# A change to a kernel

A Trainium2 kernel in raw Bass. Each change is traced through the code before it is run; then its result is given, and at the end why.

## The inputs

From the reference program:

~~~python
kernel_name = 'mk_adj_resnorm_d2_adj_r2_10c3be'
~~~

The reference program's inputs, by name, type and shape:

~~~text
x: float32 [128, 64, 384]
adj: float32 [128, 64, 64]
L0_gnn_Wq: float32 [384, 384]
L0_gnn_bq: float32 [384]
L0_gnn_Wk: float32 [384, 384]
L0_gnn_bk: float32 [384]
L0_gnn_Wv: float32 [384, 384]
L0_gnn_bv: float32 [384]
L0_gnn_beta: float32 []
L1_gnn_Wl: float32 [2, 384, 384]
L1_gnn_bl: float32 [2, 384]
L1_gnn_Ws: float32 [2, 384, 384]
L1_gnn_bs: float32 [2, 384]
L1_gnn_Wr: float32 [2, 384, 384]
L1_gnn_br: float32 [2, 384]
L1_gnn_ln_w: float32 [2, 384]
L1_gnn_ln_b: float32 [2, 384]
~~~

## The kernel

This version passes the check below. Parts that the changes do not touch are left out, as marked.

~~~python
from contextlib import ExitStack
import concourse.bass as bass
from concourse import mybir
F32 = mybir.dt.float32
F32R = mybir.dt.float32r
ALU = mybir.AluOpType
ACT = mybir.ActivationFunctionType
AX_X = mybir.AxisListType.X
B, N, D, H = 128, 64, 384, 12
HD = D // H
P = 128
KC = D // P
GRAPHS = P // N
T = 2
TOK = T * P
UNITS = B * N // TOK
ROWG = P // HD
HC = H // ROWG
PAIRS = H // 2
# ... lines 20 to 22 left out
MW = D + 2
# ... lines 24 to 28 left out
SCALE_DI = float(D) ** -0.5
EPS_OUTER, EPS_INNER, EPS_SUM = 1e-5, 1e-12, 1e-10
EARLY, MID, LATE, FINAL = 2, 1, 0, -1
LEFT, RIGHT, SELF = 0, 1, 2
W_V, W_Q, W_K, W_LATE = 0, 1, 2, 3
class Step:
    def __init__(self, s):
        self.s = s
    def has(self, stage):
        return 0 <= self.s + stage < UNITS
    def unit(self, stage):
# ... lines 40 to 45 stand in the diff
    def dma_count(self, stage):
        value = 16 * ((self.s + stage) // 2 + 1)
        return value if value > 0 else None
    def count_pair(self, stage):
# ... lines 50 to 55 left out
def need(eng, sem, value):
    if value is not None:
        eng.wait_ge(sem, value)
def steps(emit):
    for s in range(-STAGES_BEFORE, UNITS + STAGES_AFTER):
        emit(Step(s))
def resnorm_kernel(nc, x, xT, adj, adjT, w, w_qk, cols, bv, vectors, out):
    ctx = ExitStack()
    with ctx:
        def sb(name, shape, dt=F32):
            return ctx.enter_context(nc.sbuf_tensor(name, shape, dt))
        def sem(name):
            return ctx.enter_context(nc.semaphore(name))
        w_hi = sb("w_hi", [P, NW, KC, D], F32R)
        w_lo = sb("w_lo", [P, NW, KC, D], F32R)
        kT = sb("kT", [P, KC, TOK])
        ident = sb("ident", [P, P])
        hlr = sb("hlr", [P, T, 2, MPAD])
        rows = sb("rows", [P, 9, D])
        x_in = sb("x_in", [P, 2, T, D])
        xT_in = sb("xT_in", [P, 2, KC, TOK])
        adj_in = sb("adj_in", [P, 2, T + 1, N])
        adjT_in = sb("adjT_in", [P, 2, T + 1, P])
        adj_side = sb("adj_side", [P, 2, T + 1, 2, P])
        adj_diag = sb("adj_diag", [P, 2, T + 1, N])
        v_halves = sb("v_halves", [P, T, GRAPHS, H * VW])
        xT_hi = sb("xT_hi", [P, KC, TOK], F32R)
        xT_lo = sb("xT_lo", [P, KC, TOK], F32R)
# ... lines 84 to 90 stand in the diff
        e_di = sb("e_di", [P, T, 2, N])
        aT = sb("aT", [P, T, 2, P])
# ... lines 93 to 101 stand in the diff
        RAW_OF = {W_V: 2}
        qk_raw = late[:, 0:2 * KC * D].rearrange("p (m n k c) -> p m n k c", m=KC, n=2, k=KC)
        w_raw = [late[:, r * KC * D:(r + 1) * KC * D].rearrange("p (k d) -> p k d", k=KC)
                 for r in range(RAW)]
        columns = sb("columns", [P, 4 * KC + 1])
        bq_col, bk_col, g0_col, b0_col = (columns[:, i * KC:(i + 1) * KC] for i in range(4))
        beta_col = columns[:, 4 * KC:4 * KC + 1]
        diag_sel = sb("diag_sel", [P, N])
        minus_half = sb("minus_half", [P, T])
# ... lines 111 to 113 left out
        v_stage = sb("v_stage", [P, T, H, VW])
        score_mask = sb("score_mask", [P, T, N])
        score_add = sb("score_add", [P, T, N])
        row_max = sb("row_max", [P, T * H])
        r_sum = sb("r_sum", [P, T, H])
        u_max, u_bias = sb("u_max", [P, T]), sb("u_bias", [P, T])
        z_di = sb("z_di", [P, T])
        diag_junk = sb("diag_junk", [P, T, N])
        diag, dz, den, den_sq = sb("diag", [P, T]), sb("dz", [P, T]), sb("den", [P, 2, T]), sb("den_sq", [P, 2, T])
        def norm_tiles(name):
            return (sb(f"{name}_six", [P, T, 6]), sb(f"{name}_mv", [P, T, 2]), sb(f"{name}_var", [P, T]),
                    sb(f"{name}_rstd", [P, T]), sb(f"{name}_shift", [P, T]))
        ln0_six, ln0_mv, ln0_var, ln0_rstd, ln0_shift = norm_tiles("ln0")
        ln1_six, ln1_mv, ln1_var, ln1_rstd, ln1_shift = norm_tiles("ln1")
        ln2_six, ln2_mv, ln2_var, ln2_rstd, ln2_shift = norm_tiles("ln2")
        ln3_six, ln3_mv, ln3_var, ln3_rstd, ln3_shift = norm_tiles("ln3")
        bank = [ctx.enter_context(nc.psum_tensor(f"bank{i}", [P, BANK], F32)) for i in range(8)]
# ... lines 131 to 145 left out
        CTX_BANKS = [[bank[5], bank[4]], [bank[6], bank[7]]]
# ... lines 147 to 167 left out
        ln0_stats, ln0_aggr, ln0_eps, ln0_rs, ln0_sh = (
            sem(n) for n in ("ln0_stats", "ln0_aggr", "ln0_eps", "ln0_rs", "ln0_sh"))
# ... lines 170 to 180 left out
        ln1_den, ln1_stats, ln1_aggr, ln1_eps, ln1_rs, ln1_sh = (
            sem(n) for n in ("ln1_den", "ln1_stats", "ln1_aggr", "ln1_eps", "ln1_rs", "ln1_sh"))
        ln3_den, ln3_stats, ln3_aggr, ln3_eps, ln3_rs = (
            sem(n) for n in ("ln3_den", "ln3_stats", "ln3_aggr", "ln3_eps", "ln3_rs"))
        z_ready = sem("z_ready")
        f_scaled, f_shifted, sum_ready = sem("f_scaled"), sem("f_shifted"), sem("sum_ready")
# ... lines 187 to 192 stand in the diff
            return FIRST_QK_BANKS[unit][m] if unit < 2 else QK_BANKS[m]
        def h_bank(unit, t):
            return FIRST_H_BANKS[t] if unit == 0 else H_BANKS[t]
        def pT_bank(unit, n):
# ... lines 197 to 201 left out
        def _(sp):
            def load_xT(st, ahead):
                need(sp, xlo_ready, st.count(ahead - 2, 1, 1))
                slot = st.slot(ahead)
                sp.dma_start(xT_in[:, slot], xT[st.unit(ahead)]).then_inc(xT_loaded[slot], 16)
            def load_x(st, ahead):
                slot = st.slot(ahead)
                need(sp, x_added, st.count(ahead - 2, 2, 2))
                sp.dma_start(x_in[:, slot], x[st.unit(ahead)]).then_inc(x_loaded[slot], 16)
                load_adj(st.unit(ahead))
            def load_adj(unit):
                slot = unit % 2
                sp.dma_start(adj_in[:, slot], adj[unit]).then_inc(adj_loaded[slot], 16)
                for g in range(GRAPHS):
                    half = slice(g * N, (g + 1) * N)
                    sp.dma_start(adjT_in[half, slot, :, half], adjT[unit, half]).then_inc(adjT_loaded[slot], 16)
            def raw_weight(n):
                if n in (3, 4):
                    sp.wait_ge(wqk_hi_set, 2 * KC)
                    sp.wait_ge(wqk_lo_set, 2 * KC)
                elif n == 5:
                    sp.wait_ge(wv_hi_set, KC)
                    sp.wait_ge(wv_lo_set, KC)
                else:
                    sp.wait_ge(w_hi_set, n - 5)
                    sp.wait_ge(w_lo_set, n - 5)
                sp.dma_start(w_raw[n % RAW], w[n]).then_inc(raw_in[n % RAW], 16)
            def move_v(st, stage):
                need(sp, v_staged, st.count(stage, 2, 2))
                need(sp, o_scaled, st.count(stage - 1, 2, 2))
                for g in range(GRAPHS):
                    for half in range(2):
                        src = v_stage[g * N:(g + 1) * N, :, half * PAIRS:(half + 1) * PAIRS, :]
                        dst = v_halves[half * N:(half + 1) * N, :, g, half * PAIRS * VW:(half + 1) * PAIRS * VW]
                        sp.dma_start(dst, src.rearrange("p t h d -> p t (h d)")).then_inc(v_moved, 16)
            sp.dma_start(xT_in[:, 0], xT[0]).then_inc(xT_loaded[0], 16)
            for m in range(KC):
                sp.dma_start(qk_raw[:, m], w_qk[m]).then_inc(qk_raw_in[m], 16)
                if m == 0:
                    sp.dma_start(columns[:, :], cols).then_inc(cols_in, 16)
            sp.dma_start(w_raw[RAW_OF[W_V]], w[W_V]).then_inc(raw_in[RAW_OF[W_V]], 16)
            sp.wait_ge(tiles_cleared, 4)
            def begin(st):
                load_adj(0)
                load_xT(st, EARLY + 1)
                sp.dma_start(bv_row, bv.partition_broadcast(P)).then_inc(bv_in, 16)
                raw_weight(3)
                raw_weight(4)
                sp.dma_start(x_in[:, 0], x[0]).then_inc(x_loaded[0], 16)
                raw_weight(5)
            def second(st):
                load_adj(1)
                sp.dma_start(x_in[:, 1], x[1]).then_inc(x_loaded[1], 16)
                move_v(st, MID)
                sp.dma_start(rows[:, 1:9, :].rearrange("p r d -> p (r d)"), vectors.partition_broadcast(P)
# ... lines 257 to 262 left out
            def step(st):
# ... lines 264 to 269 left out
                if st.has(EARLY + 1):
                    load_xT(st, EARLY + 1)
                if st.has(MID + 1):
# ... lines 273 to 279 stand in the diff
            sp.wait_ge(y_stored, 16 * UNITS)
        @block.tensor
        def _(pe):
            def product(o, pairs, first=True, final=True):
                last = len(pairs) - 1
                for n, ((l_hi, l_lo), (r_hi, r_lo)) in enumerate(pairs):
                    nc.tensor.matmul(o, l_hi, r_hi, start=first and n == 0, stop=False)
# ... lines 287 to 289 left out
            def weight(n, kc, lo=0, hi=D):
                return w_hi[:, n, kc, lo:hi], w_lo[:, n, kc, lo:hi]
            def x_tiles(unit):
                return (x0_hi, x0_lo) if unit == 0 else (xT_hi, xT_lo)
            def project_v(st, stage):
# ... lines 295 to 301 left out
                for t in range(T):
                    tok = slice(t * P, (t + 1) * P)
                    for kc in range(KC):
                        if unit == 0 and t == 0:
                            pe.wait_ge(wv_hi_set, kc + 1)
                            pe.wait_ge(wv_lo_set, kc + 1)
                        done = product(v_banks(unit)[t][:, 0:D], [((hi[:, kc, tok], lo[:, kc, tok]), weight(W_V, kc))],
                                       first=kc == 0, final=kc == KC - 1)
# ... lines 310 to 347 left out
            def transpose_probs(st):
# ... lines 349 to 355 left out
                for t in range(T):
                    need(pe, p_ready, st.count(MID, 2, t + 1))
                    for j in range(PAIRS):
                        n = t * PAIRS + j
                        m, r = j // 2, j % 2
                        done = nc.tensor.transpose(pT_bank(unit, n // 4)[:, (n % 4) * P:(n % 4 + 1) * P],
                                                   probs[:, t, m, r].rearrange("p s k -> p (s k)"), ident[:, :])
                        if n % 4 == 3:
                            done.then_inc(pT_psum, 1)
            def attend(st):
                need(pe, v_moved, st.count(MID, 64, 64))
                for t in range(T):
                    need(pe, pT_ready, st.count(MID, 3, 2 + t))
                    o = O_BANKS[t][:, 0:H * VW].rearrange("p (h d) -> p h d", h=H)
# ... lines 370 to 377 left out
            def transpose_h(st):
                if st.has(EARLY):
                    need(pe, qk_ready, st.count(EARLY, 6, 6))
                need(pe, pT_ready, st.count(MID, 3, 3))
                for t in range(T):
# ... lines 383 to 389 stand in the diff
                need(pe, z_ready, st.count(LATE, 2, 2))
                for kc in range(KC):
                    for t in range(T):
                        at = (kc % 2) * TOK + t * P
                        done = nc.tensor.transpose(HT_BANKS[kc // 2][:, at:at + P],
                                                   c0[:, t, kc * P:(kc + 1) * P], ident[:, :])
                    if kc != 0:
                        done.then_inc(hT_psum, 1)
            def gram(st, l):
                if l == 0:
                    need(pe, self_ready, st.count(LATE, 4, 0))
                for t in range(T):
                    need(pe, hT_ready, st.count(LATE, 5, t + 1 if l == 0 else 5))
                    for kc in range(KC):
                        for g in range(GRAPHS):
                            a = hT[:, t, kc, g * N:(g + 1) * N]
                            done = nc.tensor.matmul(U_BANK[l][g * N:(g + 1) * N, t * N:(t + 1) * N], a, a,
                                                    start=kc == 0, stop=kc == KC - 1)
                done.then_inc(u_psum, 1)
            def project_h(st, l, t, m, dst):
                return product(dst[:, 0:D], [((hT_hi[:, t, kc, :], hT_lo[:, t, kc, :]), weight(W_LATE + 3 * l + m, kc))
                                             for kc in range(KC)])
            def project_sides(st, l):
# ... lines 413 to 426 left out
            def transpose_e(st, l):
                need(pe, hlr_ready, st.count(LATE, 8, 4 * l + 1))
                for t in range(T):
                    need(pe, e_ready, st.count(LATE, 4, 2 * l + t + 1))
                    done = nc.tensor.transpose(AT_BANK[l][:, t * P:(t + 1) * P],
                                               e_di[:, t].rearrange("p s k -> p (s k)"), ident[:, :])
                done.then_inc(eT_psum, 1)
            def project_self(st, l, t):
                if st.unit(LATE) == 0 and t == 0:
                    pe.wait_ge(w_hi_set, 3 + 3 * l)
                    pe.wait_ge(w_lo_set, 3 + 3 * l)
                need(pe, hlr_ready, st.count(LATE, 8, 4 * l + 2 + t))
                project_h(st, l, t, SELF, SELF_BANKS[l][t]).then_inc(self_psum, 1)
            def mix(st, l):
                need(pe, hlr_ready, st.count(LATE, 8, 4 * l + 4))
                need(pe, aT_ready, st.count(LATE, 2, l + 1))
                for m in (LEFT, RIGHT):
                    for t in range(T):
                        for g in range(GRAPHS):
                            rows_of, o = slice(g * N, (g + 1) * N), turn(t, g)
                            done = nc.tensor.matmul(CTX_BANKS[l][t][o * N:(o + 1) * N, 0:MW], aT[rows_of, t, m, rows_of],
                                                    hlr[rows_of, t, m, 0:MW], start=m == LEFT, stop=m == RIGHT)
                        if m == RIGHT:
                            done.then_inc(ctx_psum, 1)
            pe.wait_ge(mask_steps, 2)
            for n in range(PREWARM):
                nc.tensor.matmul(bank[7][:, 0:P], ident[:, :], ident[:, :], start=True, stop=True)
# ... lines 454 to 457 left out
            def second(st):
# ... lines 459 to 462 left out
                project_qk(st, 1)
                attend(st)
                project_qk(st, 2)
# ... lines 466 to 471 stand in the diff
                    begin(st)
# ... lines 473 to 478 stand in the diff
                    project_sides(st, 0)
                    transpose_e(st, 0)
                    project_self(st, 0, 0)
                    project_self(st, 0, 1)
                    mix(st, 0)
# ... lines 484 to 487 left out
                if late:
# ... lines 489 to 493 left out
                if mid:
                    attend(st)
                if late:
                    gram(st, 1)
                    project_sides(st, 1)
                    transpose_e(st, 1)
                    project_self(st, 1, 0)
                if mid:
                    transpose_h(st)
                if late:
# ... lines 504 to 510 left out
        def _(act):
# ... lines 512 to 517 left out
            def split_v_weight():
                act.wait_ge(raw_in[RAW_OF[W_V]], 16)
                for kc in range(KC):
                    nc.scalar.activation(w_hi[:, W_V, kc], w_raw[RAW_OF[W_V]][:, kc], ACT.Copy).then_inc(wv_hi_set, 1)
# ... lines 522 to 527 left out
            def split_x(st):
                slot = st.slot(EARLY)
# ... lines 530 to 535 left out
                nc.scalar.activation(hi[:, :, :], xT_in[:, slot], ACT.Copy).then_inc(xhi_ready, 1)
# ... lines 537 to 546 left out
            def exp_scores(st, t):
                need(act, s_shifted, st.count(MID, 2, t + 1))
                nc.scalar.activation(probs[:, t], probs[:, t], ACT.Exp).then_inc(p_ready, 1)
            def take_pT(st):
                need(act, o_psum, st.count(MID - 1, 2, 2))
                for n in range(3):
                    need(act, pT_psum, st.count(MID, 3, n + 1))
                    nc.scalar.activation(pT[:, 4 * n:4 * n + 4, :].rearrange("p j q -> p (j q)"),
                                         pT_bank(st.unit(MID), n)[:, :], ACT.Copy).then_inc(pT_ready, 1)
            def take_hT(st):
                need(act, u_psum, st.count(MID, 2, 0))
                need(act, hTlo_ready, st.count(MID, 4, 0))
                for t in range(T):
                    need(act, hT_psum, st.count(MID, 4, t + 1))
                    nc.scalar.activation(hT[:, t], h_bank(st.unit(MID), t)[:, 0:D].rearrange("p (k i) -> p k i", k=KC), ACT.Copy
                                         ).then_inc(hT_ready, 1)
            def split_hT(st):
                need(act, hT_ready, st.count(MID, 5, 2))
                for t in range(T):
                    need(act, self_psum, st.count(MID, 4, t + 1 - 2))
                    nc.scalar.activation(hT_hi[:, t], hT[:, t], ACT.Copy).then_inc(hThi_ready, 1)
            def take_zT(st):
                need(act, u_psum, st.count(LATE, 2, 1))
                for kc in range(KC):
                    need(act, hT_psum, st.count(LATE, 4, 3 if kc < 2 else 4))
                    at = (kc % 2) * TOK
                    nc.scalar.activation(hT[:, :, kc, :],
                                         HT_BANKS[kc // 2][:, at:at + TOK].rearrange("p (t i) -> p t i", t=T),
                                         ACT.Relu, bias=b0_col[:, kc:kc + 1], scale=g0_col[:, kc:kc + 1]
                                         ).then_inc(hT_ready, 1)
            def split_zT(st):
                need(act, self_psum, st.count(LATE, 4, 2))
                need(act, hTlo_ready, st.count(LATE, 4, 2))
                need(act, hT_ready, st.count(LATE, 5, 5))
                for t in range(T):
                    nc.scalar.activation(hT_hi[:, t], hT[:, t], ACT.Copy).then_inc(hThi_ready, 1)
            def exp_gram(st, l):
                need(act, u_bias_ready, st.count(LATE, 2, l + 1))
                need(act, eT_psum, st.count(LATE, 2, l))
                need(act, dz_ready, st.count(LATE, 2, l))
                for t in range(T):
                    nc.scalar.activation(e_di[:, t], U_BANK[l][:, t * N:(t + 1) * N].unsqueeze(1).to_broadcast([P, 2, N]),
                                         ACT.Exp, bias=u_bias[:, t:t + 1], scale=SCALE_DI,
                                         accum_out=z_di[:, t:t + 1]).then_inc(e_ready, 1)
            def scale_self(st, l):
                need(act, diag_ready, st.count(LATE, 2, l + 1))
                need(act, self_ready, st.count(LATE, 4, 2 * l + 1))
                nc.scalar.activation(h_self[:, 0], h_self[:, 0], ACT.Copy, scale=diag[:, 0:1]).then_inc(self_scaled, 1)
            def scale_turned(st, l):
                need(act, ctx_ready[1 - l], st.count(LATE - 1 + l, 2, 2))
                need(act, self_ready, st.count(LATE, 4, 2 * l + 2))
                for g in range(GRAPHS):
                    rows_of, o = slice(g * N, (g + 1) * N), turn(1, g)
                    nc.scalar.activation(self_turned[o * N:(o + 1) * N], h_self[rows_of, 1], ACT.Copy,
                                         scale=diag[rows_of, 1:2]).then_inc(self_scaled, 1)
            def normalize(st, stage, tile, rstd, shift, s_shift, ready):
                need(act, s_shift, st.count(stage, 1, 1))
                for t in range(T):
                    nc.scalar.activation(tile(t), tile(t), ACT.Identity, bias=shift[:, t:t + 1],
                                         scale=rstd[:, t:t + 1]).then_inc(ready, 1)
            def normalize_inner(st):
                need(act, ln1_sh, st.count(LATE, 1, 1))
# ... lines 609 to 616 stand in the diff
                split_qk_weights()
                scale_bq()
                take_qk(st, 0)
                split_v_weight()
                take_qk(st, 1)
                take_qk(st, 2)
            def second(st):
# ... lines 624 to 626 left out
                exp_scores(st, 0)
                exp_scores(st, 1)
                take_pT(st)
# ... lines 630 to 632 left out
                take_qk(st, 2)
                normalize_h(st)
                take_hT(st)
                split_hT(st)
# ... lines 637 to 642 stand in the diff
                    begin(st)
                    return
# ... lines 645 to 650 stand in the diff
                    exp_gram(st, 0)
                    scale_self(st, 0)
                    scale_turned(st, 0)
                if mid:
                    exp_scores(st, 0)
                if late:
                    normalize_inner(st)
                if mid:
                    exp_scores(st, 1)
# ... lines 660 to 662 left out
                if late:
                    take_zT(st)
                if mid:
                    take_pT(st)
                if late:
                    split_zT(st)
                if early:
                    take_qk(st, 2)
# ... lines 671 to 677 stand in the diff
                if late:
                    scale_self(st, 1)
                if mid:
                    split_hT(st)
                if late:
                    scale_turned(st, 1)
            steps(step)
        @block.vector
        def _(dve):
# ... lines 687 to 698 left out
            def split_v_weight():
                dve.wait_ge(raw_in[RAW_OF[W_V]], 16)
                for kc in range(KC):
                    dve.wait_ge(wv_hi_set, kc + 1)
# ... lines 703 to 709 left out
            def stats(st, stage, per, k, src, src_sem, six, mv, s_six, s_mv):
                for t in range(T):
                    need(dve, src_sem, st.count(stage, per, k + t + 1))
                    nc.vector.bn_stats(six[:, t], src(t)).then_inc(s_six, 1)
                for t in range(T):
                    need(dve, s_six, st.count(stage, per, k + t + 1))
                    nc.vector.bn_aggr(mv[:, t], six[:, t]).then_inc(s_mv, 1)
            def shift(st, stage, mv, rstd, out, s_rstd, s_out, per=1, k=1):
                need(dve, s_rstd, st.count(stage, per, k))
                nc.vector.scalar_tensor_tensor(out=out[:, :], in0=mv[:, :, 0], scalar=-1.0, in1=rstd[:, :],
                                               op0=ALU.mult, op1=ALU.mult).then_inc(s_out, 1)
# ... lines 721 to 731 left out
            def make_add(st):
                slot = st.slot(EARLY)
# ... lines 734 to 736 left out
                nc.vector.tensor_scalar(score_mask[:, :, :], adj_in[:, slot, 0:T], 0.0, -NEG, ALU.is_le, ALU.mult
                                        ).then_inc(mask_ready, 1)
                need(dve, mask_ready, st.count(EARLY, 1, 1))
                nc.vector.scalar_tensor_tensor(out=score_add[:, :, :], in0=adj_in[:, slot, 0:T], scalar=beta_col,
                                               in1=score_mask[:, :, :], op0=ALU.mult, op1=ALU.add
                                               ).then_inc(add_ready, 1)
            def mask_scores(st, lo, hi):
                need(dve, s_psum, st.count(MID, 1, 1))
                need(dve, add_ready, st.count(MID, 1, 1))
                need(dve, pT_psum, st.count(MID - 1, 3, 3))
                add = score_add[:, :, :].unsqueeze(2).to_broadcast([P, T, HC, N])
                for r in range(lo, hi):
                    nc.vector.tensor_tensor(probs[:, :, :, r % 2, r // 2, :],
                                            S_BANKS[r][:, 0:T * HC * N].rearrange("p (t m k) -> p t m k", t=T, m=HC),
                                            add, ALU.add).then_inc(s_masked, 1)
            def max_scores(st, t):
                need(dve, s_masked, st.count(MID, 4, 4))
                nc.vector.tensor_reduce(row_max[:, t * H:(t + 1) * H],
                                        probs[:, t].rearrange("p m r s k -> p (m r s) k"), AX_X, ALU.max
                                        ).then_inc(max_ready, 1)
            def heads_out(st):
                for t in range(T):
                    need(dve, o_psum, st.count(MID, 2, t + 1))
# ... lines 760 to 770 stand in the diff
                                        ).then_inc(ln0_eps, 1)
            def hT_low(st):
                for t in range(T):
                    need(dve, hThi_ready, st.count(MID, 4, t + 1))
                    nc.vector.tensor_tensor(hT_lo[:, t], hT[:, t], hT_hi[:, t].bitcast(F32), ALU.subtract
                                            ).then_inc(hTlo_ready, 1)
            def zT_low(st):
                need(dve, hT_ready, st.count(LATE, 5, 5))
                for t in range(T):
                    need(dve, hThi_ready, st.count(LATE, 4, 2 + t + 1))
                    nc.vector.tensor_tensor(hT_lo[:, t], hT[:, t], hT_hi[:, t].bitcast(F32), ALU.subtract
                                            ).then_inc(hTlo_ready, 1)
            def max_gram(st, l):
                need(dve, u_psum, st.count(LATE, 2, l + 1))
                nc.vector.tensor_reduce(u_max[:, :], U_BANK[l][:, 0:T * N].rearrange("p (t k) -> p t k", t=T),
                                        AX_X, ALU.max).then_inc(u_max_ready, 1)
                need(dve, u_max_ready, st.count(LATE, 2, l + 1))
                nc.vector.tensor_scalar(u_bias[:, :], u_max[:, :], -SCALE_DI, None, ALU.mult
                                        ).then_inc(u_bias_ready, 1)
            def take_diag(st, l):
                slot = st.slot(LATE)
                need(dve, adj_ready, st.count(LATE, 3, 3))
                need(dve, e_ready, st.count(LATE, 4, 2 * l + 2))
                nc.vector.tensor_tensor(diag_junk[:, :, :], e_di[:, :, 0, :], adj_diag[:, slot, entries(l)], ALU.mult
# ... lines 795 to 797 left out
                nc.vector.tensor_reduce(diag[:, :], diag_junk[:, :, :], AX_X, ALU.add).then_inc(diag_ready, 1)
                need(dve, diag_ready, st.count(LATE, 2, l + 1))
                nc.vector.scalar_tensor_tensor(out=dz[:, :], in0=z_di[:, :], scalar=EPS_SUM / 2, in1=diag[:, :],
                                               op0=ALU.mult, op1=ALU.add).then_inc(dz_ready, 1)
            def sides_bias(st, l, t, m):
                need(dve, hlr_psum, st.count(LATE, 8, 4 * l + 2 * t + m + 1))
                need(dve, ctx_psum, st.count(LATE, 4, 2 * l))
                nc.vector.tensor_tensor(hlr[:, t, m, 0:D], HLR_BANKS[l][2 * t + m][:, 0:D], bias_row[l][m], ALU.add
                                        ).then_inc(hlr_ready, 1)
            def mask_aT(st, l):
                slot = st.slot(LATE)
                need(dve, ctx_psum, st.count(LATE, 4, 2 * l))
                need(dve, eT_psum, st.count(LATE, 2, l + 1))
                nc.vector.tensor_tensor(aT[:, :, :, :],
                                        AT_BANK[l][:, 0:T * P].rearrange("p (t i) -> p t i", t=T).unsqueeze(2)
                                        .to_broadcast([P, T, 2, P]),
                                        adj_side[:, slot, entries(l)], ALU.mult).then_inc(aT_ready, 1)
            def self_bias(st, l):
                for t in range(T):
                    need(dve, self_psum, st.count(LATE, 4, 2 * l + t + 1))
                    nc.vector.tensor_tensor(h_self[:, t], SELF_BANKS[l][t][:, 0:D], bias_row[l][SELF], ALU.add
                                            ).then_inc(self_ready, 1)
# ... lines 820 to 831 stand in the diff
                    rows_of, o = slice(g * N, (g + 1) * N), turn(1, g)
                    turned = slice(o * N, (o + 1) * N)
# ... lines 834 to 840 stand in the diff
                nc.vector.scalar_tensor_tensor(out=den_sq[:, l], in0=den[:, l], scalar=EPS_INNER, in1=den[:, l],
# ... lines 842 to 848 stand in the diff
                need(dve, s_mv, st.count(stage, 2, 2))
# ... lines 850 to 870 stand in the diff
            def begin(st):
                split_x0()
                split_qk_weights()
                split_v_weight()
                make_add(st)
            def second(st):
                mask_scores(st, 0, 4)
                max_scores(st, 0)
                max_scores(st, 1)
# ... lines 880 to 883 left out
                heads_out(st)
                stats_outer(st)
                shift(st, MID, ln0_mv, ln0_rstd, ln0_shift, ln0_rs, ln0_sh)
# ... lines 887 to 892 stand in the diff
                    begin(st)
# ... lines 894 to 899 stand in the diff
                if late:
                    max_gram(st, 0)
                if st.unit(LATE) == 0:
                    split_weight(6)
                    split_weight(7)
                if mid:
                    mask_scores(st, 0, 4)
                if late:
                    sides_bias(st, 0, 0, LEFT)
                    take_diag(st, 0)
                    sides_bias(st, 0, 0, RIGHT)
                    sides_bias(st, 0, 1, LEFT)
                    sides_bias(st, 0, 1, RIGHT)
                    mask_aT(st, 0)
# ... lines 914 to 916 left out
                if mid:
                    max_scores(st, 0)
                if late:
                    make_ctx(st, LATE, 0)
                    stats_inner(st, LATE, 0, ln1_den, ln1_stats, ln1_aggr, ln1_eps, ln1_six, ln1_mv, ln1_var)
                if mid:
                    max_scores(st, 1)
                if late:
# ... lines 925 to 958 left out
        def _(pool):
# ... lines 960 to 975 left out
            nc.gpsimd.memset(hlr[:, :, :, D:MW], 1.0).then_inc(tiles_cleared, 1)
            pool.wait_ge(tiles_cleared, 4)
            nc.gpsimd.memset(diag_junk[:, 0, 0:1], 0.0).then_inc(consts_set, 1)
            def split_x(st):
                need(pool, xhi_ready, st.count(EARLY, 1, 1))
                slot = st.slot(EARLY)
                need(pool, xT_loaded[slot], st.dma_count(EARLY))
                nc.gpsimd.tensor_tensor(xT_lo[:, :, :], xT_in[:, slot], xT_hi[:, :, :].bitcast(F32), ALU.subtract
                                        ).then_inc(xlo_ready, 1)
            def split_adj(st):
                slot = st.slot(MID)
                need(pool, adjT_loaded[slot], st.count_pair(MID))
                need(pool, adj_loaded[slot], st.dma_count(MID))
                need(pool, aT_ready, st.count(MID - 2, 2, 2))
                need(pool, junk_ready, st.count(MID - 2, 2, 2))
                nc.gpsimd.tensor_tensor(adj_diag[:, slot], adj_in[:, slot],
                                        diag_sel[:, :].unsqueeze(1).to_broadcast([P, T + 1, N]), ALU.mult
                                        ).then_inc(adj_ready, 1)
                nc.gpsimd.affine_select(out=adj_side[:, slot, :, LEFT, :], in_=adjT_in[:, slot], compare_op=ALU.is_gt,
                                        fill=0.0, base=0, pattern=[[0, T + 1], [-1, P]], channel_multiplier=1
                                        ).then_inc(adj_ready, 1)
                nc.gpsimd.affine_select(out=adj_side[:, slot, :, RIGHT, :], in_=adjT_in[:, slot], compare_op=ALU.is_gt,
                                        fill=0.0, base=0, pattern=[[0, T + 1], [1, P]], channel_multiplier=-1
                                        ).then_inc(adj_ready, 1)
            def shift_scores(st, t):
                need(pool, max_ready, st.count(MID, 2, t + 1))
                s = probs[:, t].rearrange("p m r s k -> p (m r s) k")
# ... lines 1003 to 1019 stand in the diff
                    split_adj(st)
                if mid:
                    shift_scores(st, 0)
                if late:
                    inverse_root(st, LATE, 1, 1, ln1_eps, ln1_var, ln1_rstd, ln1_rs)
                if mid:
                    shift_scores(st, 1)
                if final:
                    inverse_root(st, FINAL, 1, 1, ln3_eps, ln3_var, ln3_rstd, ln3_rs)
                    inverse_root(st, FINAL, 1, 1, ln2_eps, ln2_var, ln2_rstd, ln2_rs)
                if mid:
                    add_x(st)
                if mid:
                    inverse_root(st, MID, 1, 1, ln0_eps, ln0_var, ln0_rstd, ln0_rs)
            steps(step)
_SHAPE = (B, N, D)
# ... lines 1036 to 1069 left out
~~~

## The check

Each version is built for the chip and then run in the instruction-level simulator with its race detector on. The run must end, and the outputs must be finite and agree with the reference within bounds. A version can fail by a data race, a semaphore race, a deadlock, NaN or inf, wrong values, a read of memory that it has not written, or a refusal by the build. The simulator fills memory that was never written with NaN and refuses most reads of bytes that still belong to an earlier tile.

## Change 1, to the kernel above

~~~diff
--- before.py
+++ after.py
@@ -40,6 +40,8 @@
         return self.s + stage
     def slot(self, stage):
         return (self.s + stage) % 2
+    def h_slot(self, stage):
+        return (self.s + stage) % 3
     def count(self, stage, per, k):
         value = (self.s + stage) * per + k
         return value if value > 0 else None
@@ -84,7 +86,7 @@
         qT = sb("qT", [P, KC, TOK])
         pT = sb("pT", [P, T * PAIRS, P])
         probs = sb("probs", [P, T, HC, 2, 2, N])
-        h0 = sb("h0", [P, 2, T, D])
+        h0 = sb("h0", [P, 3, T, D])
         hT = sb("hT", [P, T, KC, P])
         hT_hi = sb("hT_hi", [P, T, KC, P], F32R)
         hT_lo = sb("hT_lo", [P, T, KC, P], F32R)
@@ -93,9 +95,8 @@
         late = sb("late", [P, 9 * D])
         h_self = late[:, 0:2 * D].rearrange("p (t d) -> p t d", t=T)
         c0 = late[:, 2 * D:4 * D].rearrange("p (t d) -> p t d", t=T)
-        c1 = late[:, 4 * D:6 * D].rearrange("p (t d) -> p t d", t=T)
+        c1 = [late[:, at:at + 2 * D].rearrange("p (t d) -> p t d", t=T) for at in (4 * D, 7 * D)]
         self_turned = late[:, 6 * D:7 * D]
-        c = [c0, c1]
         x0_hi, x0_lo = (tile[:, :, :, :].rearrange("p t k i -> p (t k i)").rearrange("p (k n) -> p k n", k=KC)
                         for tile in (hT_hi, hT_lo))
         RAW = 3
@@ -187,6 +188,8 @@
         ln2_stats, ln2_aggr, ln2_eps, ln2_rs, ln2_sh = (
             sem(n) for n in ("ln2_stats", "ln2_aggr", "ln2_eps", "ln2_rs", "ln2_sh"))
         y_ready, y_stored = sem("y_ready"), sem("y_stored")
+        def context(unit, l):
+            return c0 if l == 0 else c1[unit % 2]
         def v_banks(unit):
             return FIRST_V_BANKS[unit] if unit < 2 else V_BANKS
         def qk_bank(unit, m):
@@ -273,7 +276,7 @@
                     load_x(st, MID + 1)
                 if st.has(FINAL):
                     need(sp, y_ready, st.count(FINAL, 2, 2))
-                    sp.dma_start(out[st.unit(FINAL)], c1).then_inc(y_stored, 16)
+                    sp.dma_start(out[st.unit(FINAL)], context(st.unit(FINAL), 1)).then_inc(y_stored, 16)
                 if st.has(EARLY):
                     move_v(st, EARLY)
             steps(step)
@@ -383,7 +386,7 @@
                     need(pe, h0_ready, st.count(MID, 2, t + 1))
                     for kc in range(KC):
                         done = nc.tensor.transpose(h_bank(st.unit(MID), t)[:, kc * P:(kc + 1) * P],
-                                                   h0[:, st.slot(MID), t, kc * P:(kc + 1) * P], ident[:, :])
+                                                   h0[:, st.h_slot(MID), t, kc * P:(kc + 1) * P], ident[:, :])
                     done.then_inc(hT_psum, 1)
             def transpose_z(st):
                 need(pe, self_ready, st.count(LATE, 4, 2))
@@ -466,6 +469,23 @@
                 project_v(st, EARLY)
                 transpose_h(st)
                 scores(st, EARLY)
+            def next_to_last(st):
+                gram(st, 0)
+                project_sides(st, 0)
+                transpose_e(st, 0)
+                project_self(st, 0, 0)
+                project_self(st, 0, 1)
+                mix(st, 0)
+                transpose_probs(st)
+                attend(st)
+                transpose_z(st)
+                gram(st, 1)
+                project_sides(st, 1)
+                transpose_e(st, 1)
+                project_self(st, 1, 0)
+                transpose_h(st)
+                project_self(st, 1, 1)
+                mix(st, 1)
             def step(st):
                 late, mid, early = st.has(LATE), st.has(MID), st.has(EARLY)
                 if st.unit(EARLY) == 0:
@@ -473,6 +493,9 @@
                     return
                 if st.unit(MID) == 0:
                     second(st)
+                    return
+                if st.unit(MID) == UNITS - 1:
+                    next_to_last(st)
                     return
                 if late:
                     gram(st, 0)
@@ -609,8 +632,11 @@
                 for t in range(T):
                     nc.scalar.activation(c0[:, t], c0[:, t], ACT.Identity, bias=ln1_shift[:, t:t + 1],
                                          scale=ln1_rstd[:, t:t + 1]).then_inc(z_ready, 1)
+            def normalize_final(st):
+                c = context(st.unit(FINAL), 1)
+                normalize(st, FINAL, lambda t: c[:, t], ln2_rstd, ln2_shift, ln2_sh, y_ready)
             def normalize_h(st):
-                slot = st.slot(MID)
+                slot = st.h_slot(MID)
                 normalize(st, MID, lambda t: h0[:, slot, t], ln0_rstd, ln0_shift, ln0_sh, h0_ready)
             def begin(st):
                 split_x(st)
@@ -637,6 +663,23 @@
                 split_weight(6)
                 split_weight(7)
                 split_weight(8)
+            def next_to_last(st):
+                exp_gram(st, 0)
+                exp_scores(st, 0)
+                exp_scores(st, 1)
+                scale_self(st, 0)
+                scale_turned(st, 0)
+                take_pT(st)
+                normalize_inner(st)
+                take_zT(st)
+                split_zT(st)
+                exp_gram(st, 1)
+                normalize_h(st)
+                take_hT(st)
+                scale_self(st, 1)
+                split_hT(st)
+                scale_turned(st, 1)
+                normalize_final(st)
             def step(st):
                 late, mid, early, final = st.has(LATE), st.has(MID), st.has(EARLY), st.has(FINAL)
                 if st.unit(EARLY) == 0:
@@ -645,6 +688,9 @@
                 if st.unit(MID) == 0:
                     second(st)
                     return
+                if st.unit(MID) == UNITS - 1:
+                    next_to_last(st)
+                    return
                 if early:
                     split_x(st)
                 if late:
@@ -671,7 +717,7 @@
                 if late:
                     exp_gram(st, 1)
                 if final:
-                    normalize(st, FINAL, lambda t: c1[:, t], ln2_rstd, ln2_shift, ln2_sh, y_ready)
+                    normalize_final(st)
                 if mid:
                     normalize_h(st)
                     take_hT(st)
@@ -760,11 +806,11 @@
                     o = O_BANKS[t][:, 0:H * VW].rearrange("p (h d) -> p h d", h=H)
                     nc.vector.reciprocal(r_sum[:, t, :], o[:, :, HD]).then_inc(r_sum_ready, 1)
                     need(dve, r_sum_ready, st.count(MID, 2, t + 1))
-                    nc.vector.tensor_tensor(h0[:, st.slot(MID), t, :].rearrange("p (h d) -> p h d", h=H),
+                    nc.vector.tensor_tensor(h0[:, st.h_slot(MID), t, :].rearrange("p (h d) -> p h d", h=H),
                                             o[:, :, 0:HD], r_sum[:, t, :].unsqueeze(2).to_broadcast([P, H, HD]),
                                             ALU.mult).then_inc(o_scaled, 1)
             def stats_outer(st):
-                slot = st.slot(MID)
+                slot = st.h_slot(MID)
                 stats(st, MID, 2, 0, lambda t: h0[:, slot, t], x_added, ln0_six, ln0_mv, ln0_stats, ln0_aggr)
                 need(dve, ln0_aggr, st.count(MID, 2, 2))
                 nc.vector.tensor_scalar(ln0_var[:, :], ln0_mv[:, :, 1], EPS_OUTER, None, ALU.add
@@ -820,12 +866,12 @@
             def make_ctx(st, stage, l):
                 need(dve, dz_ready, st.count(stage, 2, l + 1))
                 if l == 1:
-                    need(dve, y_stored, st.count(stage - 1, 16, 16))
+                    need(dve, y_stored, st.count(stage - 2, 16, 16))
                 need(dve, ctx_psum, st.count(stage, 4, 2 * l + 1))
                 nc.vector.tensor_tensor(den[:, l, 0:1], CTX_BANKS[l][0][:, D:D + 1], dz[:, 0:1], ALU.add
                                         ).then_inc(den_ready, 1)
                 need(dve, self_scaled, st.count(stage, 6, 3 * l + 1))
-                nc.vector.tensor_tensor(c[l][:, 0], CTX_BANKS[l][0][:, 0:D], h_self[:, 0], ALU.add
+                nc.vector.tensor_tensor(context(st.unit(stage), l)[:, 0], CTX_BANKS[l][0][:, 0:D], h_self[:, 0], ALU.add
                                         ).then_inc(ctx_ready[l], 1)
                 need(dve, ctx_psum, st.count(stage, 4, 2 * l + 2))
                 for g in range(GRAPHS):
@@ -834,7 +880,7 @@
                     nc.vector.tensor_tensor(den[turned, l, 1:2], CTX_BANKS[l][1][turned, D:D + 1], dz[rows_of, 1:2], ALU.add
                                             ).then_inc(den_ready, 1)
                 need(dve, self_scaled, st.count(stage, 6, 3 * l + 3))
-                nc.vector.tensor_tensor(c[l][:, 1], CTX_BANKS[l][1][:, 0:D], self_turned, ALU.add
+                nc.vector.tensor_tensor(context(st.unit(stage), l)[:, 1], CTX_BANKS[l][1][:, 0:D], self_turned, ALU.add
                                         ).then_inc(ctx_ready[l], 1)
             def stats_inner(st, stage, l, s_den, s_six, s_mv, s_eps, six, mv, var):
                 need(dve, den_ready, st.count(stage, 6, 3 * l + 3))
@@ -842,7 +888,7 @@
                                                op0=ALU.mult, op1=ALU.mult).then_inc(s_den, 1)
                 for t in range(T):
                     need(dve, ctx_ready[l], st.count(stage, 2, t + 1))
-                    nc.vector.bn_stats(six[:, t], c[l][:, t]).then_inc(s_six, 1)
+                    nc.vector.bn_stats(six[:, t], context(st.unit(stage), l)[:, t]).then_inc(s_six, 1)
                 for t in range(T):
                     need(dve, s_six, st.count(stage, 2, t + 1))
                     nc.vector.bn_aggr(mv[:, t], six[:, t]).then_inc(s_mv, 1)
@@ -850,21 +896,23 @@
                 need(dve, s_den, st.count(stage, 1, 1))
                 nc.vector.tensor_tensor(var[:, :], mv[:, :, 1], den_sq[:, l], ALU.add).then_inc(s_eps, 1)
             def final_affine(st):
-                for t in range(T):
-                    nc.vector.scalar_tensor_tensor(out=c1[:, t], in0=c1[:, t], scalar=ln3_mv[:, t, 0:1],
+                c = context(st.unit(FINAL), 1)
+                for t in range(T):
+                    nc.vector.scalar_tensor_tensor(out=c[:, t], in0=c[:, t], scalar=ln3_mv[:, t, 0:1],
                                                    in1=g1_row, op0=ALU.subtract, op1=ALU.mult).then_inc(f_scaled, 1)
                 for t in range(T):
                     need(dve, f_scaled, st.count(FINAL, 2, t + 1))
                     need(dve, ln3_rs, st.count(FINAL, 1, 1))
-                    nc.vector.scalar_tensor_tensor(out=c1[:, t], in0=c1[:, t], scalar=ln3_rstd[:, t:t + 1],
+                    nc.vector.scalar_tensor_tensor(out=c[:, t], in0=c[:, t], scalar=ln3_rstd[:, t:t + 1],
                                                    in1=b1_row, op0=ALU.mult, op1=ALU.add).then_inc(f_shifted, 1)
             def final_sum(st):
-                slot = st.slot(FINAL)
+                slot = st.h_slot(FINAL)
+                c = context(st.unit(FINAL), 1)
                 for t in range(T):
                     need(dve, f_shifted, st.count(FINAL, 2, t + 1))
-                    nc.vector.scalar_tensor_tensor(out=c1[:, t], in0=c1[:, t], scalar=0.0, in1=h0[:, slot, t],
+                    nc.vector.scalar_tensor_tensor(out=c[:, t], in0=c[:, t], scalar=0.0, in1=h0[:, slot, t],
                                                    op0=ALU.max, op1=ALU.add).then_inc(sum_ready, 1)
-                stats(st, FINAL, 2, 0, lambda t: c1[:, t], sum_ready, ln2_six, ln2_mv, ln2_stats, ln2_aggr)
+                stats(st, FINAL, 2, 0, lambda t: c[:, t], sum_ready, ln2_six, ln2_mv, ln2_stats, ln2_aggr)
                 need(dve, ln2_aggr, st.count(FINAL, 2, 2))
                 nc.vector.tensor_scalar(ln2_var[:, :], ln2_mv[:, :, 1], EPS_OUTER, None, ALU.add
                                         ).then_inc(ln2_eps, 1)
@@ -887,6 +935,39 @@
                 split_weight(5)
                 stage_v(st, EARLY)
                 hT_low(st)
+            def next_to_last(st):
+                make_ctx(st, FINAL, 1)
+                max_gram(st, 0)
+                mask_scores(st, 0, 4)
+                max_scores(st, 0)
+                max_scores(st, 1)
+                sides_bias(st, 0, 0, LEFT)
+                take_diag(st, 0)
+                sides_bias(st, 0, 0, RIGHT)
+                sides_bias(st, 0, 1, LEFT)
+                sides_bias(st, 0, 1, RIGHT)
+                mask_aT(st, 0)
+                self_bias(st, 0)
+                make_ctx(st, LATE, 0)
+                stats_inner(st, LATE, 0, ln1_den, ln1_stats, ln1_aggr, ln1_eps, ln1_six, ln1_mv, ln1_var)
+                shift(st, LATE, ln1_mv, ln1_rstd, ln1_shift, ln1_rs, ln1_sh)
+                heads_out(st)
+                zT_low(st)
+                max_gram(st, 1)
+                stats_outer(st)
+                sides_bias(st, 1, 0, LEFT)
+                take_diag(st, 1)
+                stats_inner(st, FINAL, 1, ln3_den, ln3_stats, ln3_aggr, ln3_eps, ln3_six, ln3_mv, ln3_var)
+                sides_bias(st, 1, 0, RIGHT)
+                shift(st, MID, ln0_mv, ln0_rstd, ln0_shift, ln0_rs, ln0_sh)
+                final_affine(st)
+                sides_bias(st, 1, 1, LEFT)
+                sides_bias(st, 1, 1, RIGHT)
+                mask_aT(st, 1)
+                final_sum(st)
+                self_bias(st, 1)
+                hT_low(st)
+                shift(st, FINAL, ln2_mv, ln2_rstd, ln2_shift, ln2_rs, ln2_sh)
             def step(st):
                 late, mid, early, final = st.has(LATE), st.has(MID), st.has(EARLY), st.has(FINAL)
                 if st.unit(EARLY) == 0:
@@ -894,6 +975,9 @@
                     return
                 if st.unit(MID) == 0:
                     second(st)
+                    return
+                if st.unit(MID) == UNITS - 1:
+                    next_to_last(st)
                     return
                 if final:
                     make_ctx(st, FINAL, 1)
@@ -1003,17 +1087,29 @@
                 nc.gpsimd.tensor_tensor(s, s, row_max[:, t * H:(t + 1) * H].unsqueeze(2).to_broadcast([P, H, N]),
                                         ALU.subtract).then_inc(s_shifted, 1)
             def add_x(st):
-                slot = st.slot(MID)
+                slot, h_slot = st.slot(MID), st.h_slot(MID)
                 need(pool, x_loaded[slot], st.dma_count(MID))
                 for t in range(T):
                     need(pool, o_scaled, st.count(MID, 2, t + 1))
-                    nc.gpsimd.tensor_tensor(h0[:, slot, t], h0[:, slot, t], x_in[:, slot, t], ALU.add
+                    nc.gpsimd.tensor_tensor(h0[:, h_slot, t], h0[:, h_slot, t], x_in[:, slot, t], ALU.add
                                             ).then_inc(x_added, 1)
             def inverse_root(st, stage, per, k, s_eps, var, rstd, s_rstd):
                 need(pool, s_eps, st.count(stage, per, k))
                 nc.gpsimd.tensor_tensor(rstd[:, :], var[:, :], minus_half[:, :], ALU.pow).then_inc(s_rstd, 1)
+            def next_to_last(st):
+                split_adj(st)
+                shift_scores(st, 0)
+                shift_scores(st, 1)
+                inverse_root(st, LATE, 1, 1, ln1_eps, ln1_var, ln1_rstd, ln1_rs)
+                add_x(st)
+                inverse_root(st, MID, 1, 1, ln0_eps, ln0_var, ln0_rstd, ln0_rs)
+                inverse_root(st, FINAL, 1, 1, ln3_eps, ln3_var, ln3_rstd, ln3_rs)
+                inverse_root(st, FINAL, 1, 1, ln2_eps, ln2_var, ln2_rstd, ln2_rs)
             def step(st):
                 late, mid, early, final = st.has(LATE), st.has(MID), st.has(EARLY), st.has(FINAL)
+                if st.unit(MID) == UNITS - 1:
+                    next_to_last(st)
+                    return
                 if early and not st.unit(EARLY) == 0:
                     split_x(st)
                 if mid:
~~~

### Trace

1. Hunks in order.
 - `Step.h_slot`: new index, unit modulo 3.
 - `h0`: grows from 2 to 3 slots.
 - `c1`: becomes two buffers, `late` columns 4D:6D and 7D:9D. The list `c` goes and `context(unit, l)` comes in.
 - SP store: reads `context(unit, 1)`.
 - PE: `transpose_h` uses `h_slot`; a new `next_to_last` runs when `st.unit(MID) == UNITS - 1`.
 - ACT: `normalize_final`, `normalize_h` on `h_slot`, and `next_to_last`.
 - DVE: `heads_out`, `stats_outer`, `make_ctx`, `stats_inner`, `final_affine` and `final_sum` are re-indexed. The `y_stored` wait moves from `stage - 1` to `stage - 2`. `next_to_last` is added.
 - Pool: `add_x` uses two slots; `next_to_last` is added.

2. Ranges. TOK = 256, so UNITS = 128*64/256 = 32. The new body runs at s = 30, with MID unit 31, LATE unit 30 and FINAL unit 29. EARLY would be unit 32, which does not exist, so omitting the early work is consistent.

3. Does h0 rotate safely? `heads_out` writes unit u at s = u-1 and `final_sum` reads it at s = u+1.
 - At s = 30 the write of unit 31 uses slot 1, unit 30 has slot 0, and `final_sum` of unit 29 reads slot 2.
 - `heads_out` now precedes `final_sum`, and the slots differ.
 - Slot 1 was last used by unit 28, whose `final_sum` ran at s = 29 earlier on DVE.
 - The writers `heads_out`, `add_x` and `normalize_h`, and the readers `stats_outer`, `transpose_h` and `final_sum`, all use `h_slot`. Closed.

4. Space. h0 grows by 2*384*4 = 3072 bytes per partition. `late` stays at 9D. The large printed tiles, with NW taken as nine weights, come to roughly 200,000 bytes against about 212,992 usable by the Trainium skill's SBUF page. That is not within 5 KiB of the limit.

5. Does the second c1 overlay something live? Columns 7D:9D lie inside `w_raw[2]`, which is 6D:9D and last holds weight 8.
 - Unit 0 uses 4D:6D. Unit 1 first writes 7D:9D in `make_ctx(st, FINAL, 1)` at s = 2.
 - By then PE's `project_self(st, 1, 0)` of unit 0 has passed `pe.wait_ge(w_hi_set, 3 + 3 * l)` and the same on `w_lo_set`, both 6, so weights 3 to 8 are split.
 - DVE has waited on `self_psum` from those products. `self_turned` ends at 7D, so there is no overlap. Closed.

6. Who protects c1 against the store that still reads it? Unit u shares its buffer with unit u-2, so `need(dve, y_stored, st.count(stage - 2, 16, 16))` names the right store. With stage = FINAL and unit u, the value is 16*(u-1). For u = 2 at s = 3 it is 16. Units 0 and 1 give -16 and 0, hence no wait.
 Can increments other than those of store u-2 meet that value?
 - Every store issues `.then_inc(y_stored, 16)` on one semaphore.
 - Store 0 is issued at s = 1 after y_ready >= 2. Store 1 is issued at s = 2 after y_ready >= 4.
 - `normalize_final` of unit 1 depends on `make_ctx` of unit 1, whose wait value is 0 and so is skipped.
 - Nothing on the printed path from unit 1's context to its store requires y_stored >= 16. The only SP wait on `y_stored` shown is the final `16 * UNITS`. Lines 264 to 269 of SP's step are left out.

7. The state at unit 2 follows. Store 1 can be in flight when DVE waits for 16. If store 0 is in flight too, increments from store 1 on engines that finished early can combine with a partial count from store 0 to give 16. The Trainium skill's DMA page says DMAs on the same queue are not ordered in completion, and that two DMAs in flight sharing one semaphore can satisfy a wait for the earlier one before it has landed. Its remedy is one semaphore per in-flight slot. Issue order on SP alone therefore does not close this.

8. Does the old form have the same trait? Before, the value for unit u was 16*u, the total of all stores through u-1. Store u cannot be issued before `make_ctx(u)`, so 16*u was the whole sum of what could be issued, and only full completion met it. The change lowers the target by one store while another store may be outstanding.
 The neighbouring input loads keep two transfers in flight with `xT_loaded[slot]`, `x_loaded[slot]` and `adj_loaded[slot]`. `y_stored` did not gain a slot.

9. A middle trip, u = 16 at s = 17: the wait is 240, covering stores 0 to 14, while store 15 was issued at s = 16. `make_ctx(15)` only waited for 224, and store 15 is free to be incomplete. The same doubt recurs. At u = 29 inside `next_to_last` it is 448 with store 28 outstanding.

10. Deadlock in `next_to_last`, first half.
 - DVE's `max_scores` precede Pool's `shift_scores`, which feed ACT's `exp_scores` before `scale_self`. DVE reaches `make_ctx(st, LATE, 0)` with those done.
 - `take_pT` precedes `normalize_inner`, so PE's `attend` gets pT_ready before `transpose_z`.
 - `heads_out` waits for `attend`, which does not need it. This is acyclic.

11. Second half.
 - `stats_outer` feeds Pool's ln0 root, placed before ln3, and DVE's `stats_inner` for FINAL follows.
 - `project_self(st, 1, 0)` needs hlr_ready through its sixth increment, given by `sides_bias(st, 1, 0, RIGHT)` before the MID `shift`.
 - `transpose_h` needs h0_ready from `normalize_h`. `split_hT` needs `project_self(st, 1, 1)`, which needs `sides_bias(st, 1, 1, LEFT)`.
 - `scale_self(st, 1)` needs `self_bias(st, 1)`, which has no wait on `normalize_final`. No cycle is seen.

12. PSUM order: `attend` now precedes `transpose_z`, so `O_BANKS` could be pending while `HT_BANKS` are written. The bank assignments are left out (lines 131 to 145), so this cannot be decided. If those banks overlapped, `transpose_z` has no printed wait on o_scaled.

13. Weighing. New operands keep the engines and memories of the old ones. Indexing, space and the order of the special step hold on the printed lines. The fault met first is the `y_stored` wait of unit 2: target 16, two unordered stores on one semaphore. It is structural, although a schedule in which stores finish promptly still gives right values. A detector that follows increments should report it as a semaphore race, with the overwrite of c1 under a running store as its consequence. A less certain second place is the unseen bank overlap.

Verdict before the run: it fails with a semaphore race (chance of passing: 21 in 100).

### Result

The version failed with a semaphore race.

~~~text
SemaphoreRace: DVE (I-21387) waits for semaphore $197 y_stored >= 480, which can be met by SP (I-548) (incremented it to 480) and also by SP (I-550) (incremented it to 496): on hardware the wait may pass after either.
~~~

## Trying a fix

Steps 7 to 9 found this fault. DVE's `y_stored >= 480` is `make_ctx` of unit 31. SP I-548, store 29, reaches 480; I-550, store 30, reaches 496, unordered with it. Each `c1` buffer needs its own completion semaphore, counted per slot.

~~~diff
--- before.py
+++ after.py
@@ -188,5 +188,5 @@
         ln2_stats, ln2_aggr, ln2_eps, ln2_rs, ln2_sh = (
             sem(n) for n in ("ln2_stats", "ln2_aggr", "ln2_eps", "ln2_rs", "ln2_sh"))
-        y_ready, y_stored = sem("y_ready"), sem("y_stored")
+        y_ready, y_stored = sem("y_ready"), [sem("y_stored0"), sem("y_stored1")]
         def context(unit, l):
             return c0 if l == 0 else c1[unit % 2]
@@ -277,9 +277,10 @@
                 if st.has(FINAL):
                     need(sp, y_ready, st.count(FINAL, 2, 2))
-                    sp.dma_start(out[st.unit(FINAL)], context(st.unit(FINAL), 1)).then_inc(y_stored, 16)
+                    sp.dma_start(out[st.unit(FINAL)], context(st.unit(FINAL), 1)).then_inc(y_stored[st.slot(FINAL)], 16)
                 if st.has(EARLY):
                     move_v(st, EARLY)
             steps(step)
-            sp.wait_ge(y_stored, 16 * UNITS)
+            for slot in range(2):
+                sp.wait_ge(y_stored[slot], 16 * (UNITS // 2))
         @block.tensor
         def _(pe):
@@ -867,5 +868,5 @@
                 need(dve, dz_ready, st.count(stage, 2, l + 1))
                 if l == 1:
-                    need(dve, y_stored, st.count(stage - 2, 16, 16))
+                    need(dve, y_stored[st.slot(stage)], st.dma_count(stage - 2))
                 need(dve, ctx_psum, st.count(stage, 4, 2 * l + 1))
                 nc.vector.tensor_tensor(den[:, l, 0:1], CTX_BANKS[l][0][:, D:D + 1], dz[:, 0:1], ALU.add
~~~

For unit u the wait becomes 16*(u//2) on its slot, exactly the stores through u-2 there. The next store on that slot is u, which follows the wait through `y_ready`. Units 0 and 1 skip it; both final waits are 256. One more semaphore is needed. A left-out use of `y_stored`, or a reuse of `ln2_shift` or a PSUM bank that the old wait ordered, could still fail, though the printed lines order `ln2_shift`. Chance of passing: 85 in 100.

The patched version passed the check.

The patched version passed, so the run confirms the two semaphores, the `dma_count(stage - 2)` target and both final waits together; no hunk was run alone, and it was not run on a chip. It cures the fault and keeps the second `c1` buffer and the overlap of two stores, at the price of one semaphore. "needs its own completion semaphore" is too strong: an SP wait before the next store would also order them.

## Why change 1 failed

An increment that a wait did not count is safe when it is ordered after the wait or after the increments that the wait counted, and store 30's was ordered after neither. Before the change, the target 16u was the sum of every store issuable before `make_ctx(u)`, so only full completion met it.

The Trainium skill's DMA page gives the hardware side: with two DMAs in flight on one semaphore, the later one's early engine increments can fill the earlier one's count. A chip could overwrite the 7D:9D context while store 29 still reads it (not run).

The trace in hindsight. The forecast of a semaphore race was right. Steps 6 to 8 decided it: target 16(u-1), one shared semaphore, another store outstanding. Step 13's "The fault met first is the `y_stored` wait of unit 2: target 16" is not what was reported, for the message names the wait of the last unit. DVE had already passed unit 2's wait and the two waits of step 9, and the run reported none of them.

Step 4 assumed NW as nine. Step 6 noted SP's left-out lines, and the message shows that they do not order the last two stores before that wait. Step 12 left the bank overlap open; the patched version keeps that order and passed, so the check finds no fault there. The same holds for the order of the special step in steps 10 and 11.

To carry over. When a buffer gains a slot and its wait for a DMA completion is moved back one unit, check whether a newer DMA on the same semaphore can be in flight at that wait; if so, either order the newer DMA after the completion that the wait counts, or use one semaphore per slot and recount both the wait and the final total.
